# A change to a kernel

A Trainium2 kernel in raw Bass. Each change is traced through the code before it is run; then its result is given, and at the end why.

## The inputs

From the reference program:

~~~python
kernel_name = 'mk_hybrid_d1_jaxref_r8_39ab5f'
~~~

The reference program's inputs, by name, type and shape:

~~~text
L0_attn_a_content: float32 [4, 1024, 128]
L0_attn_a_Wq: float32 [128, 128]
L0_attn_a_Wk: float32 [128, 128]
L0_attn_a_Wv: float32 [128, 128]
L0_attn_b_w_qkv: float32 [384, 128]
L0_attn_b_w_out: float32 [128, 128]
L0_attn_b_b_out: float32 [128]
L0_ffn_router_w: float32 [128, 8]
L0_ffn_expert_bias: float32 [8]
L0_ffn_w1: float32 [8, 128, 128]
L0_ffn_w2: float32 [8, 128, 128]
L0_ffn_w3: float32 [8, 128, 128]
L0_ffn_sw1: float32 [128, 128]
L0_ffn_sw2: float32 [128, 128]
L0_ffn_sw3: float32 [128, 128]
~~~

## The kernel

This version passes the check below. Parts that the changes do not touch are left out, as marked.

~~~python
from contextlib import ExitStack
import numpy as np
import concourse.bass as bass
from concourse import mybir
F32 = mybir.dt.float32
BF16 = mybir.dt.bfloat16
F32R = mybir.dt.float32r
ALU = mybir.AluOpType
ACT = mybir.ActivationFunctionType
AX = mybir.AxisListType
P = 128
B = 4
S = 1024
D = 128
HD = 8
NG = 4
GH = 4
GR = GH * HD
NT = S // P
TILES = B * NT
CHUNK = 512
CT = CHUNK // P
CHUNKS = B * S // CHUNK
HALVES = S // CHUNK
E = 8
NE = E + 1
PRODUCTS = 3
ROWS = PRODUCTS * HD
MAXROW = ROWS
TILE_ROWS = 32
LIMBS = 2
SLOTS = 4
HEADS = NG * GH
EPS = 1e-5
SCALE = float(HD) ** -0.5
DMA = 16
GROUPS = B * NG
UNITS = NT * HALVES * 2
BLOCKS = HALVES * NT
EXPS = BLOCKS * GH
STEPS = GROUPS * UNITS
EXP_HEADS = (2, 3, 0, 1)
FFN_UNITS = HALVES * NE
LAYER_UNITS = B * FFN_UNITS
PROB_SLOTS = 4
E_BANKS = 3
WEIGH_LAG = 2
SUMS_AT = 6
A_LEAD = 44
B_LEAD = 96
B_RATE = 0.9
RELOAD = 10
LOADS = 2 * GH
ONE, TWO = "one bank", "two banks"
RING = {"turn": ONE, "v": ONE, "logits": ONE, "h1": ONE, "y": ONE, "exp": ONE, "oturn": ONE, "omix": ONE,
        "qk": TWO, "scores": TWO, "maxima": TWO, "sums": TWO, "h3": TWO}
class Buffers:
    pass
def heads_of(unit):
    pair = unit % 2
    return 2 * pair, 2 * pair + 1
def tile_half_of(unit):
    return divmod(unit % UNITS // 2, HALVES)
def group_of(n):
    return n // GROUPS, n % GROUPS // NG, n % NG
def masked_after(n):
    return n < GROUPS
# ... lines 68 to 78 left out
def diagonal(blk):
    return masked_after(blk // BLOCKS) and blk % BLOCKS % NT // CT == blk % BLOCKS // NT
def spread(work, first, last):
    out = {}
    for i, item in enumerate(work):
        out.setdefault(first + i * (last - first) // max(len(work), 1), []).append(item)
    return out
def normed(layer, c):
    return [("stats", layer, c), ("apply", layer, c)]
def projected(layer, c):
    uses = 2 if layer == 2 else 1
    return ([("turn", layer, c)] + [("qk", layer, c, use) for use in range(uses)]
            + [("v", layer, c), ("store", layer, c)])
def prepared(layer, c):
    return normed(layer, c) + [("turn", layer, c), ("logits", layer, c)]
def scores_of(unit):
    items = [("scores", unit)]
    if unit % UNITS == 1 and unit % STEPS > 1:
        items.append(("maxima", unit // UNITS - 1))
    if unit % STEPS == STEPS - 1:
        items.append(("maxima", unit // UNITS))
    return items
def attention(layer, lead, rate, side):
    base = layer * GROUPS
    at = {}
    for unit in range(lead, STEPS):
        n = unit // UNITS
        step = int((unit - lead) / rate)
        if n >= SLOTS and rate < 1:
            step = max(step, UNITS * (n - SLOTS + 1) + RELOAD)
        at.setdefault(step, []).append(unit)
    items = []
    for step in range(STEPS):
        blk, part = divmod(step + layer * STEPS, 2)
        n = blk // BLOCKS
        if step % UNITS == 0:
            following = n + SLOTS - 1
            if n > base and following < base + GROUPS:
                items.append(("load", following))
        for unit in at.get(step, ()):
            items += scores_of(unit + layer * STEPS)
        if step % UNITS == SUMS_AT and n > base:
            items.append(("sums", n - 1))
        items += side.get(step, [])
        for k in range(2):
            items.append(("exp", blk, part * 2 + k))
            whole = blk + 1 - WEIGH_LAG - base * BLOCKS
            if part and not k and whole > 0 and whole % NT == 0:
                items.append(("copy", *divmod(whole // NT - 1 + base * HALVES, HALVES)))
        if part and diagonal(blk):
            items.append(("mask", blk))
        if blk >= WEIGH_LAG + base * BLOCKS:
            items.append(("weigh", blk - WEIGH_LAG, part))
    last = (base + GROUPS) * BLOCKS
    for blk in range(last - WEIGH_LAG, last):
        items += [("weigh", blk, 0), ("weigh", blk, 1)]
    items += [("copy", base + GROUPS - 1, HALVES - 1), ("sums", base + GROUPS - 1)]
    return items
def feed_forward(layer, side):
    first = layer // 2 * LAYER_UNITS
    items = [("h1", first), ("h3", first)]
    for k in range(LAYER_UNITS):
        items += side.get(k, [])
        if k + 1 < LAYER_UNITS:
            items += [("h1", first + k + 1), ("h3", first + k + 1)]
        items.append(("y", first + k))
        if layer == 3 and k % NE == NE - 1:
            items.append(("out", k // NE))
    return items
def add_side(side, more):
    for at, items in more.items():
        side.setdefault(at, []).extend(items)
def make_plan():
    plan = []
    for c in range(4):
        plan += normed(0, c) + projected(0, c)
        if c == 1:
            plan += [("load", n) for n in range(SLOTS)] + [("wsplit",)]
    rest = [item for c in range(4, CHUNKS) for item in normed(0, c) + projected(0, c)]
    side = spread(rest, 0, A_LEAD - 4)
    for unit in range(A_LEAD):
        plan += scores_of(unit) + side.get(unit, [])
    side = {}
    for b in range(2):
        for h in range(HALVES):
            add_side(side, spread(prepared(1, b * HALVES + h), (b + 1) * NG * UNITS + SUMS_AT + 4 + 8 * h,
                                  (b + 1) * NG * UNITS + SUMS_AT + 12 + 8 * h))
    add_side(side, {STEPS - 30: [("chain", 1, 0)], STEPS - 20: [("chain", 1, 1)], 60: [("bweights",)]})
    plan += attention(0, A_LEAD, 1.0, side)
    side = {}
    for b in range(2, B):
        at = (b - 1) * FFN_UNITS
        for h in range(HALVES):
            add_side(side, spread(prepared(1, b * HALVES + h), at + 1 + 4 * h, at + 5 + 4 * h))
        add_side(side, {at + 11: [("chain", 1, b)]})
    late = []
    for c in range(CHUNKS):
        work = normed(2, c) + projected(2, c)
        at = (c + 1) * NE + 1
        if at + 6 < LAYER_UNITS:
            add_side(side, spread(work, at, at + 6))
        else:
            late += work
        if c == 1:
            add_side(side, {at + 7: [("load", GROUPS + n) for n in range(SLOTS)]})
    begin = 2 * NE + 14
    for unit in range(B_LEAD):
        at = begin + unit * (LAYER_UNITS - begin) // B_LEAD
        add_side(side, {at: scores_of(unit + STEPS)})
    plan += feed_forward(1, side)
    side = spread(late, 2, 42)
    for b in range(B - 1):
        begin = (b + 1) * NG * UNITS + SUMS_AT + 2
        mixing = [item for h in range(HALVES) for item in (("oturn", b * HALVES + h), ("omix", b * HALVES + h))]
        add_side(side, spread(mixing, begin, begin + 16))
        if b < 2:
            for h in range(HALVES):
                add_side(side, spread(prepared(3, b * HALVES + h), begin + 20 + 8 * h, begin + 28 + 8 * h))
    add_side(side, {STEPS - 30: [("chain", 3, 0)], STEPS - 20: [("chain", 3, 1)]})
    plan += attention(1, B_LEAD, B_RATE, side)
    side = {}
    add_side(side, spread([item for h in range(HALVES) for item in (("oturn", 6 + h), ("omix", 6 + h))], 2, 8))
    for b in range(2, B):
        at = (b - 1) * FFN_UNITS
        for h in range(HALVES):
            add_side(side, spread(prepared(3, b * HALVES + h), at + 1 + 4 * h, at + 5 + 4 * h))
        add_side(side, {at + 11: [("chain", 3, b)]})
    plan += feed_forward(3, side)
    return plan
class Counts:
    def __init__(self, plan):
        self.uses = {ONE: {}, TWO: {}}
        self.kind = {}
        for item in plan:
# ... lines 213 to 217 left out
        self.turns, self.scaled = {}, {}
        for item in plan:
# ... lines 220 to 224 left out
        for item in plan:
# ... lines 226 to 228 left out
    def use(self, *item):
        return self.uses[RING[item[0]]][item]
    def nth(self, *item):
        return self.kind[item[0]][item]
    def readers_of_turn(self, t):
        item = next(item for item, k in self.turns.items() if k == t)
        if item[0] == "oturn":
            return [("omix", item[1])]
        _, layer, c = item
        if layer % 2:
            return [("logits", layer, c)]
        return [("qk", layer, c, 1 if layer == 2 else 0), ("v", layer, c)]
def allocate(nc, ctx):
    m = Buffers()
    def sb(name, shape, dt=F32):
        return ctx.enter_context(nc.sbuf_tensor(name, shape, dt))
# ... lines 245 to 257 left out
    m.stats = sb("stats", [P, 2, CT, 6])
    m.mv = sb("mv", [P, 2, CT, 2])
    m.shifted = sb("shifted", [P, 2, CT])
    m.mean = sb("mean", [P, TILES])
    m.rstd = sb("rstd", [P, TILES])
    m.expo = sb("expo", [P, CT])
    m.xn = sb("xn", [P, 2, CHUNK])
    m.xt = sb("xt", [P, 2, CHUNK])
    m.x_hi, m.x_lo = (sb(name, [P, 2, S], F32R) for name in ("x_hi", "x_lo"))
    m.limbs = sb("limbs", [P, LIMBS, 2 * CHUNK], F32R)
    m.prod_c = sb("prod_c", [P, 2 * CHUNK])
    m.prod_s = sb("prod_s", [P, 2 * CHUNK])
# ... lines 270 to 288 left out
    m.logits = sb("logits", [P, 2, NT, E])
# ... lines 290 to 292 left out
    ps_one = ctx.enter_context(nc.psum_tensor("ps_one", [P, 2, CHUNK], F32))
    ps_two = ctx.enter_context(nc.psum_tensor("ps_two", [P, 2, 2 * CHUNK], F32))
    ps_sum = ctx.enter_context(nc.psum_tensor("ps_sum", [P, 2, CHUNK], F32))
# ... lines 296 to 298 left out
    m.qk_rows = nc.dram_tensor("qk_rows", (B, 2, PRODUCTS, P, S), F32R, kind="Internal").ap()
    return m
def signals(nc, ctx):
    s = Buffers()
    def sem(name):
        return ctx.enter_context(nc.semaphore(name))
    s.x_loaded = [sem(f"x_loaded{b}") for b in range(B)]
    s.a_weights, s.raw_weights, s.b_weights, s.other_weights = (
        sem(f"{k}_weights") for k in ("a", "raw", "b", "other"))
    s.cleared, s.constants, s.w_high, s.w_split = (sem(k) for k in ("cleared", "constants", "w_high", "w_split"))
    s.moments, s.stats_done, s.stats_kept, s.shifted, s.rstd_done, s.xn_done = (
        sem(k) for k in ("moments", "stats_done", "stats_kept", "shifted", "rstd_done", "xn_done"))
    s.filled = {ONE: sem("filled_one"), TWO: sem("filled_two")}
    s.freed = {ONE: sem("freed_one"), TWO: sem("freed_two")}
    s.x_low, s.product, s.rotated, s.high, s.low = (sem(k) for k in ("x_low", "product", "rotated", "high", "low"))
    s.stored = sem("stored")
    s.group_loaded = [sem(f"group_loaded{slot}") for slot in range(SLOTS)]
    s.combined, s.split, s.max_loaded = (sem(k) for k in ("combined", "split", "max_loaded"))
    s.masked, s.weighed, s.acc_copied, s.acc_cleared = (
        sem(k) for k in ("masked", "weighed", "acc_copied", "acc_cleared"))
    s.inverted, s.headed = (sem(k) for k in ("inverted", "headed"))
    s.silu_done, s.added = sem("silu_done"), sem("added")
    s.biased = sem("biased")
    s.step, s.exped, s.gated = (sem(k) for k in ("step", "exped", "gated"))
    s.put = sem("put")
    return s
def tile_cols(tile):
    return slice(tile * D, (tile + 1) * D)
def chunk_cols(c):
    return slice(c * CHUNK, (c + 1) * CHUNK)
def half_slot(c):
    return c // HALVES % 2, slice(c % HALVES * CHUNK, (c % HALVES + 1) * CHUNK)
def ffn_unit(k):
    c, e = divmod(k % LAYER_UNITS, NE)
    return 1 + k // LAYER_UNITS * 2, c, e
def sync_program(sp, m, s, a, out, plan, counts):
    def first_loads():
        def x_load(b):
            sp.dma_start(m.x[:, b * NT * D:(b + 1) * NT * D].rearrange("p (t d) -> p t d", d=D),
                         a["x"][b, :, :].rearrange("(t p) d -> p t d", p=P)).then_inc(s.x_loaded[b], DMA)
        x_load(0)
        for dst, src in ((m.w_q[:, 0, 0, :], a["a_wq"]), (m.w_q[:, 1, 0, :], a["a_wk"]), (m.w_v[:, :], a["a_wv"])):
            sp.dma_start(dst, src).then_inc(s.a_weights, DMA)
        for b in range(1, B):
            x_load(b)
        for n, (routed, shared) in enumerate((("w1", "sw1"), ("w3", "sw3"))):
            sp.dma_start(m.raw_w13[:, n, 0:E, :], a[routed].rearrange("e i o -> i e o")).then_inc(s.raw_weights, DMA)
            sp.dma_start(m.raw_w13[:, n, E, :], a[shared]).then_inc(s.raw_weights, DMA)
        sp.dma_start(m.w2[:, 0:E, :], a["w2"].rearrange("e i o -> i e o")).then_inc(s.other_weights, DMA)
        sp.dma_start(m.w2[:, E, :], a["sw2"]).then_inc(s.other_weights, DMA)
        for dst, src in ((m.w_out[:, :], a["b_wout"]), (m.b_out[:, :], a["b_bias"].partition_broadcast(P)),
                         (m.w_router[:, :], a["router"]), (m.e_bias[:, :], a["e_bias"].partition_broadcast(P))):
            sp.dma_start(dst, src).then_inc(s.other_weights, DMA)
    def b_weights():
        last = ("qk", 0, CHUNKS - 1, 0), ("v", 0, CHUNKS - 1)
        for item in last:
            sp.wait_ge(s.filled[RING[item[0]]], counts.use(*item) + 1)
        for dst, src in ((m.w_q[:, 0, 0, :], a["b_wq"]), (m.w_q[:, 1, 0, :], a["b_wk"]),
                         (m.w_q[:, 0, 1, :], a["b_wq_swapped"]), (m.w_q[:, 1, 1, :], a["b_wk_swapped"]),
                         (m.w_v[:, :], a["b_wv"]), (m.rope[:, :, :], a["rope"])):
            sp.dma_start(dst, src).then_inc(s.b_weights, DMA)
    def store(layer, c):
        b, h = divmod(c, HALVES)
        n = counts.nth("store", layer, c)
        for limb, done in ((0, s.high), (1, s.low)):
            sp.wait_ge(done, n + 1)
            for i, order in enumerate(((0, 0, 1), (0, 1, 0))):
                for row in range(PRODUCTS):
                    if order[row] == limb:
                        sp.dma_start(m.qk_rows[b, i, row, :, h * CHUNK:(h + 1) * CHUNK].bitcast(F32),
                                     m.limbs[:, limb, i * CHUNK:(i + 1) * CHUNK].bitcast(F32)).then_inc(s.stored, DMA)
    def load(n):
        layer, b, g = group_of(n)
        sp.wait_ge(s.stored, DMA * 2 * PRODUCTS * (counts.nth("store", layer * 2, b * HALVES + 1) + 1))
        if n >= SLOTS:
            last = ("exp", (n - SLOTS + 1) * BLOCKS - 1, GH - 1)
            sp.wait_ge(s.filled[ONE], counts.use(*last) + 1)
        for i, dst in enumerate((m.qx, m.kx)):
            for h in range(GH):
                sp.dma_start(dst[TILE_ROWS * h:TILE_ROWS * h + ROWS, n % SLOTS, :].bitcast(F32),
                             m.qk_rows[b, i, :, g * GR + h:(g + 1) * GR:GH, :].bitcast(F32)
                             ).then_inc(s.group_loaded[n % SLOTS], DMA)
    def load_maxima(n):
        for limb in range(LIMBS):
            sp.wait_ge(s.split, LIMBS * n + limb + 1)
            for h in range(GH):
                row = TILE_ROWS * h + MAXROW + limb
                sp.dma_start(m.qx[row:row + 1, n % SLOTS, :].bitcast(F32).rearrange("p (t q) -> p t q", q=P),
                             m.mlimbs[h * NT:(h + 1) * NT, limb, :].bitcast(F32)).then_inc(s.max_loaded, DMA)
    def store_out(c):
        b, h = divmod(c, HALVES)
        sp.wait_ge(s.added, counts.scaled[("y", LAYER_UNITS + (c + 1) * NE - 1)] + 1)
        rows = out[b, h * CHUNK:(h + 1) * CHUNK, :].rearrange("(t p) d -> p t d", p=P)
        sp.dma_start(rows, m.x[:, chunk_cols(c)].rearrange("p (t d) -> p t d", d=D)).then_inc(s.put, DMA)
    first_loads()
    for kind, *of in plan:
# ... lines 395 to 402 left out
        elif kind == "out":
            store_out(*of)
    sp.wait_ge(s.put, DMA * CHUNKS)
    sp.wait_ge(s.a_weights, DMA * 3)
    sp.wait_ge(s.b_weights, DMA * 6)
    sp.wait_ge(s.raw_weights, DMA * 4)
    sp.wait_ge(s.other_weights, DMA * 6)
def pool_program(pool, m, s, plan, counts):
    def clear():
# ... lines 412 to 426 left out
    def split_weights():
        pool.wait_ge(s.raw_weights, DMA * 4)
        for n in range(2):
            pool.tensor_scalar(m.w_hi[:, n, :, :], m.raw_w13[:, n, :, :], 1.0, 0.0, ALU.mult, ALU.add
                               ).then_inc(s.w_high, 1)
            pool.wait_ge(s.w_high, n + 1)
            pool.tensor_tensor(m.w_lo[:, n, :, :], m.raw_w13[:, n, :, :], m.w_hi[:, n, :, :].bitcast(F32),
                               ALU.subtract).then_inc(s.w_split, 1)
    def deviations(layer, c):
        i = counts.nth("stats", layer, c)
        pool.wait_ge(s.stats_kept, i + 1)
        if i >= 2:
            pool.wait_ge(s.rstd_done, i - 1)
        pool.tensor_scalar(m.shifted[:, i % 2, :], m.mv[:, i % 2, :, 1], EPS, 0.0, ALU.add, ALU.add
                           ).then_inc(s.shifted, 1)
        pool.wait_ge(s.shifted, i + 1)
        pool.tensor_tensor(m.rstd[:, c * CT:(c + 1) * CT], m.shifted[:, i % 2, :], m.expo[:, :], ALU.pow
                           ).then_inc(s.rstd_done, 1)
    def apply(layer, c):
        i = counts.nth("apply", layer, c)
        pool.wait_ge(s.rstd_done, counts.nth("stats", layer, c) + 1)
        if i >= 2:
            turned = [item for item in counts.turns if item[0] == "turn"][i - 2]
            pool.wait_ge(s.filled[ONE], counts.use(*turned) + 1)
        for t in range(CT):
            tile = c * CT + t
            last = pool.tensor_scalar(m.xn[:, i % 2, t * P:(t + 1) * P], m.x[:, tile_cols(tile)],
                                      m.mean[:, tile:tile + 1], m.rstd[:, tile:tile + 1], ALU.subtract, ALU.mult)
        last.then_inc(s.xn_done, 1)
    def low_of_x(layer, c):
        slot, cols = half_slot(c)
        t = counts.turns[("turn", layer, c)]
        pool.wait_ge(s.freed[ONE], counts.use("turn", layer, c) + 1)
        pool.tensor_tensor(m.x_lo[:, slot, cols], m.xt[:, t % 2, :], m.x_hi[:, slot, cols].bitcast(F32),
                           ALU.subtract).then_inc(s.x_low, 1)
    def rotate(layer, c):
        pool.wait_ge(s.product, c + 1)
        pool.tensor_tensor(m.prod_c[:, :], m.prod_c[:, :], m.prod_s[:, :], ALU.add).then_inc(s.rotated, 1)
        n = counts.nth("store", layer, c)
        pool.wait_ge(s.high, n + 1)
        pool.tensor_tensor(m.limbs[:, 1, :], m.prod_c[:, :], m.limbs[:, 0, :].bitcast(F32), ALU.subtract
                           ).then_inc(s.low, 1)
    def split_max(n):
        pool.wait_ge(s.freed[TWO], counts.use("maxima", n) + 1)
        if n:
            pool.wait_ge(s.max_loaded, DMA * LIMBS * GH * n)
        pool.tensor_scalar(m.mlimbs[:, 0, :], m.turned_max[:, :], 1.0, 0.0, ALU.mult, ALU.add).then_inc(s.split, 1)
        pool.wait_ge(s.split, LIMBS * n + 1)
        pool.tensor_tensor(m.mlimbs[:, 1, :], m.turned_max[:, :], m.mlimbs[:, 0, :].bitcast(F32), ALU.subtract
                           ).then_inc(s.split, 1)
    def mask(blk):
        d = counts.nth("mask", blk)
        pool.wait_ge(s.freed[ONE], counts.use("exp", blk, GH - 1) + 1)
        if d >= 2:
            earlier = [item for item in counts.kind["mask"]][d - 2][1]
            pool.wait_ge(s.weighed, earlier + 1)
        at = blk % CT * P
        pool.tensor_tensor(m.pdiag[:, d % 2, :, :], m.probs[:, blk % PROB_SLOTS, :, at:at + P],
                           m.causal[:, :].unsqueeze(1).to_broadcast([P, GH, P]), ALU.mult).then_inc(s.masked, 1)
    def add_heads(n):
        _, b, g = group_of(n)
        cols = m.x[:, b * NT * D:(b + 1) * NT * D].rearrange("p (t d) -> p t d", t=NT)[:, :, g * GR:(g + 1) * GR]
        pool.wait_ge(s.freed[TWO], counts.use("sums", n) + 1)
        pool.tensor_tensor(cols, cols, m.heads[:, :, :, :].rearrange("p t h d -> p t (h d)"), ALU.add
                           ).then_inc(s.headed, 1)
    def add_scaled(item, c):
        i = counts.scaled[item]
        x = m.x[:, chunk_cols(c)]
        pool.wait_ge(s.freed[ONE], counts.use(*item) + 1)
        if i:
            pool.wait_ge(s.added, i)
        pool.tensor_tensor(x, x, m.scaled[:, i % 2, :], ALU.add).then_inc(s.added, 1)
    def add_bias(c):
        x = m.x[:, chunk_cols(c)].rearrange("p (t d) -> p t d", d=D)
        pool.wait_ge(s.added, counts.scaled[("y", (c + 1) * NE - 1)] + 1)
        pool.wait_ge(s.other_weights, DMA * 6)
        pool.wait_ge(s.xn_done, counts.nth("apply", 2, c) + 1)
        pool.wait_ge(s.stats_kept, counts.nth("stats", 2, c) + 1)
        pool.tensor_tensor(x, x, m.b_out[:, :].unsqueeze(1).to_broadcast([P, CT, D]), ALU.add).then_inc(s.biased, 1)
    clear()
    for item in plan:
        kind, *of = item
        if kind == "wsplit":
            split_weights()
        elif kind == "stats":
            deviations(*of)
        elif kind == "apply":
            apply(*of)
            if of[0] == 2:
                add_bias(of[1])
        elif kind == "turn" and of[0] % 2:
            low_of_x(*of)
        elif kind == "qk" and of[2] == 1:
            rotate(*of[:2])
        elif kind == "maxima":
            split_max(*of)
        elif kind == "mask":
            mask(*of)
        elif kind == "sums" and masked_after(of[0]):
            add_heads(*of)
# ... lines 527 to 531 left out
def scalar_program(act, m, s, plan, counts):
    def take(item):
        count = counts.use(*item)
        act.wait_ge(s.filled[ONE], count + 1)
        return m.one[count % E_BANKS]
    def turn(item):
        bank = take(item)
        t = counts.turns[item]
        if t >= 2:
            for reader in counts.readers_of_turn(t - 2):
                act.wait_ge(s.filled[RING[reader[0]]], counts.use(*reader) + 1)
            done = [k for k in counts.turns if k[0] == "turn" and k[1] % 2 and counts.turns[k] <= t - 2]
            if done:
                act.wait_ge(s.x_low, len(done))
        if item[0] == "oturn" or item[1] % 2 == 0:
            act.activation(m.xt[:, t % 2, :], bank, ACT.Copy).then_inc(s.freed[ONE], 1)
            return
        layer, c = item[1:]
        act.activation(m.xt[:, t % 2, :], bank, ACT.Copy)
        slot, cols = half_slot(c)
        before = layer // 2 * LAYER_UNITS + (c // HALVES - 1) * FFN_UNITS - 1
        if before >= 0:
            act.wait_ge(s.filled[TWO], counts.use("h3", before) + 1)
        act.activation(m.x_hi[:, slot, cols], bank, ACT.Copy).then_inc(s.freed[ONE], 1)
    def high_limb(layer, c, use):
        n = counts.nth("store", layer, c)
        if n:
            act.wait_ge(s.stored, DMA * 2 * PRODUCTS * n)
        if layer == 0:
            count = counts.use("qk", layer, c, use)
            act.wait_ge(s.filled[TWO], count + 1)
            source = m.two[count % 2]
        else:
            act.wait_ge(s.rotated, c + 1)
            source = m.prod_c[:, :]
        act.activation(m.limbs[:, 0, :], source, ACT.Copy).then_inc(s.high, 1)
    def values(layer, c):
        bank = take(("v", layer, c)).rearrange("p (t n d h) -> p t n h d", t=CT, n=NG, h=GH)
        act.wait_ge(s.constants, 1)
        if layer == 2:
            act.wait_ge(s.weighed, GROUPS * BLOCKS)
        for n in range(NG):
            last = act.activation(m.vg[:, c * CT:(c + 1) * CT, n * GH:(n + 1) * GH, 0:HD], bank[:, :, n, :, :], ACT.Copy)
        last.then_inc(s.freed[ONE], 1)
# ... lines 576 to 584 left out
    def copy_sums(n, half):
        act.wait_ge(s.weighed, BLOCKS * n + NT * (half + 1))
        if n:
            act.wait_ge(s.filled[TWO], counts.use("sums", n - 1) + 1)
        act.activation(m.sums[:, half * CHUNK:(half + 1) * CHUNK], m.acc, ACT.Copy).then_inc(s.acc_copied, 1)
    def keep_logits(layer, c):
        bank = take(("logits", layer, c))
        b, h = divmod(c, HALVES)
        chains = [item for item in counts.kind["chain"] if item[2] % 2 == b % 2 and
                  counts.nth(*item) < counts.nth("chain", layer, b)]
        if chains:
            act.wait_ge(s.gated, counts.nth(*chains[-1]) + 1)
        act.activation(m.logits[:, b % 2, h * CT:(h + 1) * CT, :].rearrange("p t e -> p (t e)"), bank[:, 0:CT * E],
                       ACT.Copy).then_inc(s.freed[ONE], 1)
    def chain_exp(layer, b):
        i = counts.nth("chain", layer, b)
        act.wait_ge(s.step, CHAIN * i + 2)
        act.activation(m.room[:, 0, :, :], m.room[:, 0, :, :], ACT.Exp).then_inc(s.exped, 1)
    def gate_silu(k):
        bank = take(("h1", k))
        if k >= 2:
            act.wait_ge(s.freed[TWO], counts.use("h3", k - 2) + 1)
        act.activation(m.silu[:, k % 2, :], bank, ACT.Silu).then_inc(s.silu_done, 1)
        act.wait_ge(s.silu_done, k + 1)
        act.sem_inc(s.freed[ONE], 1)
    def scale(item):
        bank = take(item)
        layer, c, e = ffn_unit(item[1])
        i = counts.scaled[item]
        act.wait_ge(s.gated, counts.nth("chain", layer, c // HALVES) + 1)
        act.wait_ge(s.constants, 1)
        if i >= 2:
# ... lines 617 to 621 left out
    def mixed(item):
        bank = take(item)
        i = counts.scaled[item]
        if i >= 2:
            act.wait_ge(s.added, i - 1)
        act.activation(m.scaled[:, i % 2, :], bank, ACT.Copy).then_inc(s.freed[ONE], 1)
    for item in plan:
        kind, *of = item
        if kind in ("turn", "oturn"):
            turn(item)
        elif kind == "qk" and of[2] == (1 if of[0] == 2 else 0):
            high_limb(*of)
        elif kind == "v":
            values(*of)
        elif kind == "exp":
            exponent(*of)
        elif kind == "copy":
            copy_sums(*of)
# ... lines 640 to 649 left out
CHAIN = 19
def vector_program(dve, m, s, plan, counts):
    def take(item):
        count = counts.use(*item)
        dve.wait_ge(s.filled[TWO], count + 1)
        return m.two[count % 2]
    def statistics(layer, c):
        i = counts.nth("stats", layer, c)
        b = c // HALVES
        if layer == 0:
            dve.wait_ge(s.x_loaded[b], DMA)
        elif layer == 1:
            dve.wait_ge(s.headed, (b + 1) * NG)
        elif layer == 2:
            dve.wait_ge(s.added, counts.scaled[("y", (c + 1) * NE - 1)] + 1)
        else:
            dve.wait_ge(s.added, counts.scaled[("omix", c)] + 1)
        if i >= 2:
            dve.wait_ge(s.rstd_done, i - 1)
        for t in range(CT):
            dve.bn_stats(m.stats[:, i % 2, t, :], m.x[:, tile_cols(c * CT + t)]).then_inc(s.moments, 1)
        dve.wait_ge(s.moments, (i + 1) * CT)
        for t in range(CT):
            dve.bn_aggr(m.mv[:, i % 2, t, :], m.stats[:, i % 2, t, :]).then_inc(s.stats_done, 1)
        dve.wait_ge(s.stats_done, (i + 1) * CT)
        applied = [item for item in counts.kind["apply"] if item[2] == c and item[1] < layer]
        if applied:
            dve.wait_ge(s.xn_done, counts.nth(*applied[-1]) + 1)
        dve.tensor_copy(m.mean[:, c * CT:(c + 1) * CT], m.mv[:, i % 2, :, 0]).then_inc(s.stats_kept, 1)
    def low_limb(layer, c):
        ps = take(("qk", layer, c, 0))
        dve.wait_ge(s.high, counts.nth("store", layer, c) + 1)
        dve.tensor_tensor(m.limbs[:, 1, :], ps, m.limbs[:, 0, :].bitcast(F32), ALU.subtract).then_inc(s.low, 1)
        dve.wait_ge(s.low, counts.nth("store", layer, c) + 1)
        dve.sem_inc(s.freed[TWO], 1)
    def rope_product(layer, c, use):
        ps = take(("qk", layer, c, use))
        dve.wait_ge(s.b_weights, DMA * 6)
        n = counts.nth("store", layer, c)
        if c and use == 0:
            dve.wait_ge(s.low, n)
        if c and use:
            dve.wait_ge(s.rotated, c)
        h = c % HALVES
        table = m.rope[:, use, h * CHUNK:(h + 1) * CHUNK].unsqueeze(1).to_broadcast([P, 2, CHUNK])
        dst = m.prod_s if use else m.prod_c
        dve.tensor_tensor(dst[:, :].rearrange("p (i n) -> p i n", i=2), ps.rearrange("p (i n) -> p i n", i=2), table,
                          ALU.mult).then_inc(s.freed[TWO], 1)
        if use:
            dve.wait_ge(s.freed[TWO], counts.use("qk", layer, c, use) + 1)
            dve.sem_inc(s.product, 1)
    def take_max(unit):
        ps = take(("scores", unit))
        i, half = tile_half_of(unit)
        first = heads_of(unit)[0] * NT + i
        dve.tensor_reduce(m.negmax[:, unit // UNITS % 2, half, first:first + NT + 1:NT],
                          ps.rearrange("p (h k) -> p h k", h=2), AX.X, ALU.max, negate=True
                          ).then_inc(s.freed[TWO], 1)
    def combine(n):
        last = counts.use("scores", (n + 1) * UNITS - 1)
        dve.wait_ge(s.freed[TWO], last + 1)
        if n:
            dve.wait_ge(s.split, LIMBS * n)
        dve.tensor_tensor(m.lowest[:, :], m.negmax[:, n % 2, 0, :], m.negmax[:, n % 2, 1, :], ALU.min
                          ).then_inc(s.combined, 1)
    def copy_max(n):
        ps = take(("maxima", n))
        dve.tensor_copy(m.turned_max[:, :], ps[0:GH * NT, 0:P]).then_inc(s.freed[TWO], 1)
    def finish(n):
        ps = take(("sums", n))
        _, b, g = group_of(n)
        src = ps.rearrange("p (t h r) -> p t h r", t=NT, h=GH)
        dve.reciprocal(m.recip[:, :, :, :], src[:, :, :, HD:HD + 1]).then_inc(s.inverted, 1)
        dve.wait_ge(s.inverted, n + 1)
        if masked_after(n):
            if n:
                dve.wait_ge(s.headed, n)
            dst = m.heads[:, :, :, :]
        else:
            if b >= 2:
                dve.wait_ge(s.filled[ONE], counts.use("oturn", (b - 2) * HALVES + 1) + 1)
            dst = m.attn[:, b % 2, :].rearrange("p (t n h d) -> p t n h d", t=NT, n=NG, h=GH)[:, :, g, :, :]
        dve.tensor_tensor(dst, src[:, :, :, 0:HD], m.recip[:, :, :, :].to_broadcast([P, NT, GH, HD]), ALU.mult
                          ).then_inc(s.freed[TWO], 1)
    def gated_hidden(k):
        ps = take(("h3", k))
        dve.wait_ge(s.silu_done, k + 1)
        if k >= 2:
            dve.wait_ge(s.filled[ONE], counts.use("y", k - 2) + 1)
        dve.tensor_tensor(m.hid[:, k % 2, :], m.silu[:, k % 2, :], ps[:, 0:CHUNK], ALU.mult).then_inc(s.freed[TWO], 1)
    def chain(layer, b):
        i = counts.nth("chain", layer, b)
        logits = m.logits[:, b % 2, :, :]
        prob, sel, eq, hot, sel2, hot2 = (m.room[:, n, :, :] for n in range(6))
        small, rank = m.small, m.rank[:, :, :]
        done = [CHAIN * i]
        def wide(k):
            return small[:, k, :].unsqueeze(2).to_broadcast([P, NT, E])
        def then(ins):
            done[0] += 1
            ins.then_inc(s.step, 1)
            dve.wait_ge(s.step, done[0])
        last = ("logits", layer, b * HALVES + 1)
        dve.wait_ge(s.freed[ONE], counts.use(*last) + 1)
# ... lines 754 to 773 left out
        dve.sem_inc(s.gated, 1)
    dve.memset(m.acc, 0.0).then_inc(s.acc_cleared, 1)
    for item in plan:
        kind, *of = item
        if kind == "stats":
            statistics(*of)
        elif kind == "qk":
            if of[0] == 0:
                low_limb(*of[:2])
            else:
                rope_product(*of)
        elif kind == "scores":
            take_max(*of)
        elif kind == "maxima":
            combine(*of)
            copy_max(*of)
        elif kind == "sums":
            finish(*of)
        elif kind == "h3":
            gated_hidden(*of)
        elif kind == "chain":
            chain(*of)
def tensor_program(pe, m, s, plan, counts):
    def bank_of(item):
        count = counts.use(*item)
        if count >= E_BANKS:
            pe.wait_ge(s.freed[ONE], count - E_BANKS + 1)
        return m.one[count % E_BANKS]
    def slot_of(item):
        count = counts.use(*item)
        if count >= 2:
            pe.wait_ge(s.freed[TWO], count - 1)
        return m.two[count % 2]
    def turn(layer, c):
        i = counts.nth("apply", layer, c)
        pe.wait_ge(s.xn_done, i + 1)
        bank = bank_of(("turn", layer, c))
        for t in range(CT):
            last = pe.transpose(bank[:, t * P:(t + 1) * P], m.xn[:, i % 2, t * P:(t + 1) * P], m.ident[:, :])
        last.then_inc(s.filled[ONE], 1)
    def turn_heads(c):
        b, h = divmod(c, HALVES)
        pe.wait_ge(s.freed[TWO], counts.use("sums", GROUPS + (b + 1) * NG - 1) + 1)
        bank = bank_of(("oturn", c))
        for t in range(CT):
            tile = h * CT + t
            last = pe.transpose(bank[:, t * P:(t + 1) * P], m.attn[:, b % 2, tile * D:(tile + 1) * D], m.ident[:, :])
        last.then_inc(s.filled[ONE], 1)
    def queries_keys(layer, c, use):
        t = counts.turns[("turn", layer, c)]
        pe.wait_ge(s.freed[ONE], counts.use("turn", layer, c) + 1)
        pe.wait_ge(s.b_weights if layer else s.a_weights, DMA * (6 if layer else 3))
        slot = slot_of(("qk", layer, c, use))
        for i in range(2):
            last = pe.matmul(slot[:, i * CHUNK:(i + 1) * CHUNK], m.w_q[:, i, use, :], m.xt[:, t % 2, :],
                             start=True, stop=True)
        last.then_inc(s.filled[TWO], 1)
    def values(layer, c):
        t = counts.turns[("turn", layer, c)]
        bank = bank_of(("v", layer, c))
        for k in range(CT):
            last = pe.matmul(bank[:, k * D:(k + 1) * D], m.xt[:, t % 2, k * P:(k + 1) * P], m.w_v[:, :],
                             start=True, stop=True, skip_group_check=True)
        last.then_inc(s.filled[ONE], 1)
# ... lines 838 to 850 left out
    def turn_max(n):
        pe.wait_ge(s.combined, n + 1)
        slot = slot_of(("maxima", n))
        pe.transpose(slot[0:GH * NT, 0:P], m.lowest[:, :], m.ident[:, :]).then_inc(s.filled[TWO], 1)
    def turn_sums(n):
        pe.wait_ge(s.acc_copied, HALVES * (n + 1))
        slot = slot_of(("sums", n))
        for t in range(NT):
            last = pe.transpose(slot[:, t * P:(t + 1) * P], m.sums[:, t * P:(t + 1) * P], m.ident[:, :])
        last.then_inc(s.filled[TWO], 1)
# ... lines 861 to 863 left out
        rows = slice(TILE_ROWS * h, TILE_ROWS * h + MAXROW + LIMBS)
# ... lines 865 to 879 left out
        for k, (kind, q0, q1) in enumerate(pieces_of(n, j, half, part)):
# ... lines 881 to 900 left out
    def hidden(k, w, dst):
        layer, c, e = ffn_unit(k)
        slot, cols = half_slot(c)
        x_hi, x_lo = m.x_hi[:, slot, cols], m.x_lo[:, slot, cols]
        for i, (weights, x) in enumerate(((m.w_hi, x_hi), (m.w_hi, x_lo), (m.w_lo, x_hi))):
            last = pe.matmul(dst, weights[:, w, e, :], x, start=i == 0, stop=i == 2)
        return last
    def first_hidden(k):
        layer, c, e = ffn_unit(k)
        pe.wait_ge(s.x_low, counts.nth("logits", layer, c) + 1)
        pe.wait_ge(s.w_split, 2)
        hidden(k, 0, bank_of(("h1", k))).then_inc(s.filled[ONE], 1)
    def second_hidden(k):
        hidden(k, 1, slot_of(("h3", k))[:, 0:CHUNK]).then_inc(s.filled[TWO], 1)
# ... lines 915 to 923 left out
    def mix_heads(c):
        t = counts.turns[("oturn", c)]
        pe.wait_ge(s.freed[ONE], counts.use("oturn", c) + 1)
        bank = bank_of(("omix", c))
        for k in range(CT):
            last = pe.matmul(bank[:, k * D:(k + 1) * D], m.xt[:, t % 2, k * P:(k + 1) * P], m.w_out[:, :],
                             start=True, stop=True, skip_group_check=True)
        last.then_inc(s.filled[ONE], 1)
# ... lines 932 to 962 left out
    plan = make_plan()
    counts = Counts(plan)
# ... lines 965 to 969 left out
        def _(sp):
            sync_program(sp, m, s, a, out, plan, counts)
        @block.gpsimd
        def _(pool):
            pool_program(pool, m, s, plan, counts)
        @block.scalar
        def _(act):
            scalar_program(act, m, s, plan, counts)
        @block.vector
        def _(dve):
            vector_program(dve, m, s, plan, counts)
        @block.tensor
        def _(pe):
            tensor_program(pe, m, s, plan, counts)
# ... lines 984 to 998 left out
def _rope_tables():
    half = HD // 2
    inv = (1.0 / 10000.0 ** (np.arange(0, HD, 2, dtype=np.float32) / np.float32(HD))).astype(np.float32)
    angle = (np.arange(S, dtype=np.float32)[:, None] * inv[None, :]).astype(np.float32).astype(np.float64)
    cos, sin = np.cos(angle).T, np.sin(angle).T
    rows = np.stack([np.concatenate([cos, cos]), np.concatenate([-sin, sin])])
    rows = np.broadcast_to(rows[:, None, :, None, :], (2, NG, 2 * half, GH, S)).reshape(2, P, S)
    return np.ascontiguousarray(rows.transpose(1, 0, 2)).astype(np.float32)
def kernel(**inputs):
# ... lines 1008 to 1012 left out
    args = {k[3:]: nc.dram_tensor(k, v.shape, F32, kind="ExternalInput").ap() for k, v in arrays.items()}
    out = nc.dram_tensor("out_dram", (B, S, D), F32, kind="ExternalOutput").ap()
# ... lines 1015 to 1018 left out
~~~

## The check

Each version is built for the chip and then run in the instruction-level simulator with its race detector on. The run must end, and the outputs must be finite and agree with the reference within bounds. A version can fail by a data race, a semaphore race, a deadlock, NaN or inf, wrong values, a read of memory that it has not written, or a refusal by the build. The simulator fills memory that was never written with NaN and refuses most reads of bytes that still belong to an earlier tile. The race detector takes semaphore waits and drains, with what follows from them, as order. Queue order serves between TensorE's matmuls and transposes, except in the row-tile case below; on another engine it does not order a compute instruction's write after an earlier compute instruction's read, whatever the distance. It also counts as data races, when nothing orders them, two engines on one PSUM bank and 32-partition quadrant, reads included; two matmuls from different row tiles of one tiling mode into one bank and quadrant; and two Pool instructions in which different Q7 cores both read or both write the same 16 partitions, the cores being counted from each operand's start partition. A wait on an engine's compute instruction covers its earlier compute instructions. Most reads of SBUF or PSUM bytes last written under another tensor's name are refused, padding included.

## Change 1, to the kernel above

~~~diff
--- before.py
+++ after.py
@@ -51,6 +51,7 @@
 B_RATE = 0.9
 RELOAD = 10
 LOADS = 2 * GH
+STORES = 3
 ONE, TWO = "one bank", "two banks"
 RING = {"turn": ONE, "v": ONE, "logits": ONE, "h1": ONE, "y": ONE, "exp": ONE, "oturn": ONE, "omix": ONE,
         "qk": TWO, "scores": TWO, "maxima": TWO, "sums": TWO, "h3": TWO}
@@ -83,20 +84,29 @@
     for i, item in enumerate(work):
         out.setdefault(first + i * (last - first) // max(len(work), 1), []).append(item)
     return out
-def normed(layer, c):
-    return [("stats", layer, c), ("apply", layer, c)]
-def projected(layer, c):
-    uses = 2 if layer == 2 else 1
-    return ([("turn", layer, c)] + [("qk", layer, c, use) for use in range(uses)]
-            + [("v", layer, c), ("store", layer, c)])
-def prepared(layer, c):
-    return normed(layer, c) + [("turn", layer, c), ("logits", layer, c)]
+def staged(at, *stages):
+    out = {}
+    for later, item in stages:
+        out.setdefault(at + later, []).append(item)
+    return out
+def projected_a(c):
+    return [("stats", 0, c), ("apply", 0, c), ("turn", 0, c), ("qk", 0, c, 0),
+            ("v", 0, c), ("store", 0, c)]
+def projected_b(c, at, pace):
+    stages = (("stats", 2, c), ("apply", 2, c), None, ("turn", 2, c), ("qk", 2, c, 0), ("qk", 2, c, 1),
+              ("rotate", 2, c), ("v", 2, c), ("high", 2, c), ("low", 2, c), ("store", 2, c))
+    return staged(at, *((int(k * pace), item) for k, item in enumerate(stages) if item))
+def prepared(layer, c, at, pace):
+    stages = (("stats", layer, c), ("apply", layer, c), None, None, ("turn", layer, c), None, ("logits", layer, c))
+    return staged(at, *((int(k * pace), item) for k, item in enumerate(stages) if item))
+def mixed_heads(c, at):
+    return staged(at, (0, ("oturn", c)), (3, ("omix", c)))
 def scores_of(unit):
     items = [("scores", unit)]
     if unit % UNITS == 1 and unit % STEPS > 1:
         items.append(("maxima", unit // UNITS - 1))
-    if unit % STEPS == STEPS - 1:
-        items.append(("maxima", unit // UNITS))
+    if unit % UNITS == UNITS - 1:
+        items.append(("combine", unit // UNITS))
     return items
 def attention(layer, lead, rate, side):
     base = layer * GROUPS
@@ -107,6 +117,7 @@
         if n >= SLOTS and rate < 1:
             step = max(step, UNITS * (n - SLOTS + 1) + RELOAD)
         at.setdefault(step, []).append(unit)
+    add_side(side, {max(at) + 1: [("maxima", base + GROUPS - 1)]})
     items = []
     for step in range(STEPS):
         blk, part = divmod(step + layer * STEPS, 2)
@@ -150,59 +161,61 @@
         side.setdefault(at, []).extend(items)
 def make_plan():
     plan = []
-    for c in range(4):
-        plan += normed(0, c) + projected(0, c)
-        if c == 1:
-            plan += [("load", n) for n in range(SLOTS)] + [("wsplit",)]
-    rest = [item for c in range(4, CHUNKS) for item in normed(0, c) + projected(0, c)]
-    side = spread(rest, 0, A_LEAD - 4)
+    for c in range(2):
+        plan += projected_a(c)
+    plan += [("load", 0)]
+    rest = [("load", 1)]
+    for c in range(2, CHUNKS):
+        rest += projected_a(c)
+        rest += {2: [("load", 2)], 3: [("load", 3), ("wsplit",)]}.get(c, [])
+    side = spread(rest, 1, A_LEAD - 4)
     for unit in range(A_LEAD):
         plan += scores_of(unit) + side.get(unit, [])
-    side = {}
+    side = {60: [("bweights",)]}
     for b in range(2):
         for h in range(HALVES):
-            add_side(side, spread(prepared(1, b * HALVES + h), (b + 1) * NG * UNITS + SUMS_AT + 4 + 8 * h,
-                                  (b + 1) * NG * UNITS + SUMS_AT + 12 + 8 * h))
-    add_side(side, {STEPS - 30: [("chain", 1, 0)], STEPS - 20: [("chain", 1, 1)], 60: [("bweights",)]})
+            add_side(side, prepared(1, b * HALVES + h, (b + 1) * NG * UNITS + SUMS_AT + 5 + 4 * h, 2))
+    add_side(side, {STEPS - 30: [("chain", 1, 0)], STEPS - 20: [("chain", 1, 1)]})
     plan += attention(0, A_LEAD, 1.0, side)
     side = {}
     for b in range(2, B):
         at = (b - 1) * FFN_UNITS
         for h in range(HALVES):
-            add_side(side, spread(prepared(1, b * HALVES + h), at + 1 + 4 * h, at + 5 + 4 * h))
-        add_side(side, {at + 11: [("chain", 1, b)]})
+            add_side(side, prepared(1, b * HALVES + h, at + 1 + 4 * h, 0.7))
+        add_side(side, {at + 12: [("chain", 1, b)]})
     late = []
     for c in range(CHUNKS):
-        work = normed(2, c) + projected(2, c)
         at = (c + 1) * NE + 1
-        if at + 6 < LAYER_UNITS:
-            add_side(side, spread(work, at, at + 6))
+        if at + 9 < LAYER_UNITS:
+            add_side(side, projected_b(c, at, 0.8))
         else:
-            late += work
+            late.append(c)
         if c == 1:
-            add_side(side, {at + 7: [("load", GROUPS + n) for n in range(SLOTS)]})
+            add_side(side, {at + 9: [("load", GROUPS + n) for n in range(SLOTS)]})
     begin = 2 * NE + 14
     for unit in range(B_LEAD):
         at = begin + unit * (LAYER_UNITS - begin) // B_LEAD
         add_side(side, {at: scores_of(unit + STEPS)})
     plan += feed_forward(1, side)
-    side = spread(late, 2, 42)
+    side = {}
+    for i, c in enumerate(late):
+        add_side(side, projected_b(c, 4 + 20 * i, 2))
     for b in range(B - 1):
-        begin = (b + 1) * NG * UNITS + SUMS_AT + 2
-        mixing = [item for h in range(HALVES) for item in (("oturn", b * HALVES + h), ("omix", b * HALVES + h))]
-        add_side(side, spread(mixing, begin, begin + 16))
-        if b < 2:
-            for h in range(HALVES):
-                add_side(side, spread(prepared(3, b * HALVES + h), begin + 20 + 8 * h, begin + 28 + 8 * h))
+        begin = (b + 1) * NG * UNITS + SUMS_AT + 4
+        for h in range(HALVES):
+            add_side(side, mixed_heads(b * HALVES + h, begin + 2 * h))
+            if b < 2:
+                add_side(side, prepared(3, b * HALVES + h, begin + 10 + 4 * h, 2))
     add_side(side, {STEPS - 30: [("chain", 3, 0)], STEPS - 20: [("chain", 3, 1)]})
     plan += attention(1, B_LEAD, B_RATE, side)
     side = {}
-    add_side(side, spread([item for h in range(HALVES) for item in (("oturn", 6 + h), ("omix", 6 + h))], 2, 8))
+    for h in range(HALVES):
+        add_side(side, mixed_heads(6 + h, 2 + h))
     for b in range(2, B):
         at = (b - 1) * FFN_UNITS
         for h in range(HALVES):
-            add_side(side, spread(prepared(3, b * HALVES + h), at + 1 + 4 * h, at + 5 + 4 * h))
-        add_side(side, {at + 11: [("chain", 3, b)]})
+            add_side(side, prepared(3, b * HALVES + h, at + 1 + 4 * h, 0.7))
+        add_side(side, {at + 12: [("chain", 3, b)]})
     plan += feed_forward(3, side)
     return plan
 class Counts:
@@ -302,6 +315,7 @@
     s = Buffers()
     def sem(name):
         return ctx.enter_context(nc.semaphore(name))
+    s.x_first = [sem(f"x_first{h}") for h in range(HALVES)]
     s.x_loaded = [sem(f"x_loaded{b}") for b in range(B)]
     s.a_weights, s.raw_weights, s.b_weights, s.other_weights = (
         sem(f"{k}_weights") for k in ("a", "raw", "b", "other"))
@@ -311,7 +325,7 @@
     s.filled = {ONE: sem("filled_one"), TWO: sem("filled_two")}
     s.freed = {ONE: sem("freed_one"), TWO: sem("freed_two")}
     s.x_low, s.product, s.rotated, s.high, s.low = (sem(k) for k in ("x_low", "product", "rotated", "high", "low"))
-    s.stored = sem("stored")
+    s.stored = [sem(f"stored{h}") for h in range(HALVES)]
     s.group_loaded = [sem(f"group_loaded{slot}") for slot in range(SLOTS)]
     s.combined, s.split, s.max_loaded = (sem(k) for k in ("combined", "split", "max_loaded"))
     s.masked, s.weighed, s.acc_copied, s.acc_cleared = (
@@ -326,8 +340,14 @@
     return slice(tile * D, (tile + 1) * D)
 def chunk_cols(c):
     return slice(c * CHUNK, (c + 1) * CHUNK)
+def limb_slot(m, layer, c):
+    if layer == 0 and c % 2:
+        return tuple(buf[:, :].bitcast(F32R) for buf in (m.prod_c, m.prod_s))
+    return m.limbs[:, 0, :], m.limbs[:, 1, :]
 def half_slot(c):
     return c // HALVES % 2, slice(c % HALVES * CHUNK, (c % HALVES + 1) * CHUNK)
+def early(layer, c):
+    return layer == 0 and c < 4
 def ffn_unit(k):
     c, e = divmod(k % LAYER_UNITS, NE)
     return 1 + k // LAYER_UNITS * 2, c, e
@@ -336,7 +356,10 @@
         def x_load(b):
             sp.dma_start(m.x[:, b * NT * D:(b + 1) * NT * D].rearrange("p (t d) -> p t d", d=D),
                          a["x"][b, :, :].rearrange("(t p) d -> p t d", p=P)).then_inc(s.x_loaded[b], DMA)
-        x_load(0)
+        for h in range(HALVES):
+            sp.dma_start(m.x[:, chunk_cols(h)].rearrange("p (t d) -> p t d", d=D),
+                         a["x"][0, h * CHUNK:(h + 1) * CHUNK, :].rearrange("(t p) d -> p t d", p=P)
+                         ).then_inc(s.x_first[h], DMA)
         for dst, src in ((m.w_q[:, 0, 0, :], a["a_wq"]), (m.w_q[:, 1, 0, :], a["a_wk"]), (m.w_v[:, :], a["a_wv"])):
             sp.dma_start(dst, src).then_inc(s.a_weights, DMA)
         for b in range(1, B):
@@ -360,16 +383,17 @@
     def store(layer, c):
         b, h = divmod(c, HALVES)
         n = counts.nth("store", layer, c)
-        for limb, done in ((0, s.high), (1, s.low)):
-            sp.wait_ge(done, n + 1)
-            for i, order in enumerate(((0, 0, 1), (0, 1, 0))):
-                for row in range(PRODUCTS):
-                    if order[row] == limb:
-                        sp.dma_start(m.qk_rows[b, i, row, :, h * CHUNK:(h + 1) * CHUNK].bitcast(F32),
-                                     m.limbs[:, limb, i * CHUNK:(i + 1) * CHUNK].bitcast(F32)).then_inc(s.stored, DMA)
+        rows = m.qk_rows[b].rearrange("c r p s -> (c r) p s")[:, :, h * CHUNK:(h + 1) * CHUNK].bitcast(F32)
+        high, low = (limb.bitcast(F32).rearrange("p (c s) -> p c s", c=2) for limb in limb_slot(m, layer, c))
+        sp.wait_ge(s.high, n + 1)
+        for r in (slice(0, 4, 3), slice(1, 6, 4)):
+            sp.dma_start(rows[r].rearrange("k p s -> p k s"), high).then_inc(s.stored[h], DMA)
+        sp.wait_ge(s.low, n + 1)
+        sp.dma_start(rows[2:5:2].rearrange("k p s -> p k s"), low).then_inc(s.stored[h], DMA)
     def load(n):
         layer, b, g = group_of(n)
-        sp.wait_ge(s.stored, DMA * 2 * PRODUCTS * (counts.nth("store", layer * 2, b * HALVES + 1) + 1))
+        for h in range(HALVES):
+            sp.wait_ge(s.stored[h], DMA * STORES * (counts.nth("store", layer * 2, b * HALVES + h) // HALVES + 1))
         if n >= SLOTS:
             last = ("exp", (n - SLOTS + 1) * BLOCKS - 1, GH - 1)
             sp.wait_ge(s.filled[ONE], counts.use(*last) + 1)
@@ -462,6 +486,7 @@
     def rotate(layer, c):
         pool.wait_ge(s.product, c + 1)
         pool.tensor_tensor(m.prod_c[:, :], m.prod_c[:, :], m.prod_s[:, :], ALU.add).then_inc(s.rotated, 1)
+    def low_limb(layer, c):
         n = counts.nth("store", layer, c)
         pool.wait_ge(s.high, n + 1)
         pool.tensor_tensor(m.limbs[:, 1, :], m.prod_c[:, :], m.limbs[:, 0, :].bitcast(F32), ALU.subtract
@@ -510,14 +535,16 @@
             split_weights()
         elif kind == "stats":
             deviations(*of)
-        elif kind == "apply":
+        elif kind == "apply" and not early(*of):
             apply(*of)
             if of[0] == 2:
                 add_bias(of[1])
         elif kind == "turn" and of[0] % 2:
             low_of_x(*of)
-        elif kind == "qk" and of[2] == 1:
-            rotate(*of[:2])
+        elif kind == "rotate":
+            rotate(*of)
+        elif kind == "low":
+            low_limb(*of)
         elif kind == "maxima":
             split_max(*of)
         elif kind == "mask":
@@ -553,18 +580,19 @@
         if before >= 0:
             act.wait_ge(s.filled[TWO], counts.use("h3", before) + 1)
         act.activation(m.x_hi[:, slot, cols], bank, ACT.Copy).then_inc(s.freed[ONE], 1)
-    def high_limb(layer, c, use):
+    def high_limb(layer, c):
         n = counts.nth("store", layer, c)
-        if n:
-            act.wait_ge(s.stored, DMA * 2 * PRODUCTS * n)
+        held = n - 2 if layer == 0 else n - 1
+        if held >= 0:
+            act.wait_ge(s.stored[held % HALVES], DMA * STORES * (held // HALVES + 1))
         if layer == 0:
-            count = counts.use("qk", layer, c, use)
+            count = counts.use("qk", layer, c, 0)
             act.wait_ge(s.filled[TWO], count + 1)
             source = m.two[count % 2]
         else:
             act.wait_ge(s.rotated, c + 1)
             source = m.prod_c[:, :]
-        act.activation(m.limbs[:, 0, :], source, ACT.Copy).then_inc(s.high, 1)
+        act.activation(limb_slot(m, layer, c)[0], source, ACT.Copy).then_inc(s.high, 1)
     def values(layer, c):
         bank = take(("v", layer, c)).rearrange("p (t n d h) -> p t n h d", t=CT, n=NG, h=GH)
         act.wait_ge(s.constants, 1)
@@ -629,8 +657,8 @@
         kind, *of = item
         if kind in ("turn", "oturn"):
             turn(item)
-        elif kind == "qk" and of[2] == (1 if of[0] == 2 else 0):
-            high_limb(*of)
+        elif kind == "high" or (kind == "qk" and of[0] == 0):
+            high_limb(*of[:2])
         elif kind == "v":
             values(*of)
         elif kind == "exp":
@@ -657,7 +685,7 @@
         i = counts.nth("stats", layer, c)
         b = c // HALVES
         if layer == 0:
-            dve.wait_ge(s.x_loaded[b], DMA)
+            dve.wait_ge(s.x_loaded[b] if b else s.x_first[c], DMA)
         elif layer == 1:
             dve.wait_ge(s.headed, (b + 1) * NG)
         elif layer == 2:
@@ -679,15 +707,19 @@
     def low_limb(layer, c):
         ps = take(("qk", layer, c, 0))
         dve.wait_ge(s.high, counts.nth("store", layer, c) + 1)
-        dve.tensor_tensor(m.limbs[:, 1, :], ps, m.limbs[:, 0, :].bitcast(F32), ALU.subtract).then_inc(s.low, 1)
+        high, low = limb_slot(m, layer, c)
+        dve.tensor_tensor(low, ps, high.bitcast(F32), ALU.subtract).then_inc(s.low, 1)
         dve.wait_ge(s.low, counts.nth("store", layer, c) + 1)
         dve.sem_inc(s.freed[TWO], 1)
     def rope_product(layer, c, use):
         ps = take(("qk", layer, c, use))
         dve.wait_ge(s.b_weights, DMA * 6)
         n = counts.nth("store", layer, c)
-        if c and use == 0:
+        if use == 0:
             dve.wait_ge(s.low, n)
+            if c == 0:
+                for h in range(HALVES):
+                    dve.wait_ge(s.stored[h], DMA * STORES * n // HALVES)
         if c and use:
             dve.wait_ge(s.rotated, c)
         h = c % HALVES
@@ -712,6 +744,17 @@
             dve.wait_ge(s.split, LIMBS * n)
         dve.tensor_tensor(m.lowest[:, :], m.negmax[:, n % 2, 0, :], m.negmax[:, n % 2, 1, :], ALU.min
                           ).then_inc(s.combined, 1)
+    def apply(layer, c):
+        i = counts.nth("apply", layer, c)
+        dve.wait_ge(s.rstd_done, counts.nth("stats", layer, c) + 1)
+        if i >= 2:
+            turned = [item for item in counts.turns if item[0] == "turn"][i - 2]
+            dve.wait_ge(s.filled[ONE], counts.use(*turned) + 1)
+        for t in range(CT):
+            tile = c * CT + t
+            last = dve.tensor_scalar(m.xn[:, i % 2, t * P:(t + 1) * P], m.x[:, tile_cols(tile)],
+                                     m.mean[:, tile:tile + 1], m.rstd[:, tile:tile + 1], ALU.subtract, ALU.mult)
+        last.then_inc(s.xn_done, 1)
     def copy_max(n):
         ps = take(("maxima", n))
         dve.tensor_copy(m.turned_max[:, :], ps[0:GH * NT, 0:P]).then_inc(s.freed[TWO], 1)
@@ -777,15 +820,17 @@
         kind, *of = item
         if kind == "stats":
             statistics(*of)
+        elif kind == "apply" and early(*of):
+            apply(*of)
+        elif kind == "qk" and of[0] == 0:
+            low_limb(*of[:2])
         elif kind == "qk":
-            if of[0] == 0:
-                low_limb(*of[:2])
-            else:
-                rope_product(*of)
+            rope_product(*of)
         elif kind == "scores":
             take_max(*of)
+        elif kind == "combine":
+            combine(*of)
         elif kind == "maxima":
-            combine(*of)
             copy_max(*of)
         elif kind == "sums":
             finish(*of)
~~~

### Trace

1. Hunks in order.
- `STORES = 3`: three DMAs per stored chunk.
- Plan helpers: `staged`, `projected_a`, `projected_b`, `prepared`, `mixed_heads`; new items `rotate`, `high`, `low`, `combine`.
- `scores_of`, `attention`: `combine` at the last unit of a group; the last `maxima` of a layer goes to `max(at) + 1`.
- `make_plan`: new positions.
- Semaphores: `x_first[2]`, `stored[2]`.
- `limb_slot`: odd layer-0 chunks use `prod_c`/`prod_s` as limbs. `early`: layer 0, c < 4.
- SP: x batch 0 in two loads; `store` in three DMAs; `load` waits on both `stored`.
- Pool: `rotate` split from `low_limb`; early applies skipped.
- ACT: `high_limb` waits on `stored[held % HALVES]`.
- DVE: `x_first` wait, slot limbs, rope waits, `apply`, separate `combine`.

2. Row mapping of `store`. The old orders (0,0,1) and (0,1,0) give merged rows H H L H L H. `slice(0, 4, 3)` is rows 0,3, `slice(1, 6, 4)` is 1,5, `rows[2:5:2]` is 2,4. In each pair the first row belongs to i=0 and the second to i=1, matching `"p (c s) -> p c s"`. Both sides are [128, 2, 512]. Stepped slices with a ceiling count already occur: `first:first + NT + 1:NT` must give 2. The descriptors per engine are few, far below 65,535. All six rows are right.

3. Does `stored[h]` mix increments of two stores? Layer 0: n=c, store 0 on `stored[0]` up to 48; store 2 waits `s.high` 3, whose activation waits `stored[0]` >= 48 (held=0). c=7: held=5, `stored[1]` >= 144. Layer 2: n=8, held=7, `stored[1]` >= 192; n=9, held=8, `stored[0]` >= 240. For n=8, store 6 on `stored[0]` must be over: `rope_product(2,0,0)` waits both at 16\*3\*8//2 = 192, then `product`, `rotated`, `high`. So each semaphore is full before it is raised again. This meets the Trainium skill's DMA-engine rule that only the full increment means the data landed, and that in-flight DMAs sharing a semaphore must not fill one another's count. `load` for layer 2, b=0 asks 8//2+1 = 5 and 9//2+1 = 5, that is 240 each. Right.

4. Reuse of limbs. c=1 writes `prod_c` and `prod_s`, c=2 `limbs` after store 0, c=3 prod after store 1. The low write by DVE waits `s.high`, so it inherits ACT's wait. In layer 2, `high` n waits store n-1; Pool's `low` waits `high`. The first rope write to `prod_c` comes after both 192 waits, and `prod_s` follows on the same queue after those waits. Closed by `dve.wait_ge(s.stored[h], DMA * STORES * n // HALVES)`.

5. Rope chain for c > 0. Use 0 overwrites `prod_c`; last readers are ACT `high` and Pool `low` of c-1, and `dve.wait_ge(s.low, n)` covers both since `low` waited `high`. Use 1 overwrites `prod_s` after `rotated` >= c. Pool `low` reads what Pool `rotate` wrote, ordered through `rotated`, `high`. In the plan, pace 0.8 gives offsets stats 0, apply 0, turn 2, qk 3 and 4, rotate 4, v 5, high 6, low 7, store 8; the next chunk starts at 9. Late chunks are 6 and 7 (at = 64 gives 73, not < 72), bases 4 and 24 with pace 2: low of c=6 at 22, qk of c=7 at 32. No item waits on a later one here.

6. `limb_slot` types: `prod_c[:, :].bitcast(F32R)` is the same tensor name and 4 bytes wide; ACT writes rounded values, DVE subtracts the `bitcast(F32)` view, and SP reads it as F32. The low operand mix is one PSUM, one SBUF, so the single-PSUM-input rule holds.

7. Early apply on DVE. It reads `mean` written by DVE: Pool waits `stats_kept`, then raises `rstd_done`, on which DVE waits, so the write is covered. `xn` slot i%2: i=2 waits `filled` for turn 0. `xn_done` now has two incrementers: DVE for 0..3, Pool from 4. Can Pool's fifth come before DVE's fourth? Pool's apply 4 follows `deviations(0, 4)`, which waits `stats_kept` 5; that DVE copy is after apply 3 on DVE, and a wait on a compute instruction covers earlier compute instructions of its engine. Ordered. Pool's slot 0 reuse waits turn 2 on PE, which followed DVE's write. Later overwrites of `mean` wait `xn_done`, and of `rstd` wait a later `stats_kept`.

8. x loads: chunks 0 and 1 wait `x_first[c]`; c=2.. wait `x_loaded[b]`, b >= 1. `x_loaded[0]` has no printed waiter left.

9. Does apply order equal turn order, as `counts.turns[...][i - 2]` needs? FFN, b=2: `prepared` base 19: applies (1,4) then (2,1) at 19, turns in the same order at 21; (1,5) apply 23, turn 25. b=3: base 28 with c=2, same pattern. Attention: applies 141, 145, turns 147, 151. B: applies 150, 154, turns 156, 160; late turns at 10, 30. Consistent.

10. Two `xt` slots: turn (1,5) at 25 needs logits (1,4), at 23. Turns at 30 need v(2,1), at 24, and logits (1,5), at 27. `oturn` 138 and 140, `omix` 141 and 143, next turn 156. At the end of layer 2, `oturn` 2 and 3, `omix` 5 and 6, next `prepared` 19. `x_hi` for b=2 waits h3 of unit 17, before 21. No cycle.

11. Data order: layer 1 stats at 139 follow `sums` 3 at 134. Layer 2 stats at k=(c+1)\*9+1 follow y (c+1)\*9-1. `load` 16..19 at 28 follow store (2,1) at 27 and precede scores at 32. Chain at at+12 follows logits at at+9. `load(0)` follows stores 0 and 1, and `load(1)` precedes unit 32.

12. `combine`. n at unit 32n+31; `maxima` n-1 at 32n+1 is earlier, so `split >= 2n` can be met. `lowest` is overwritten after the transpose of n-1 that `split` implies. `negmax[n % 2]` is rewritten by group n+2 only after `combine` n+1, whose `split` wait covers `combine` n. `turned_max` is rewritten after that same wait. The last maxima: A max step 467, so 468; B 461, so 462; group 15's exps start at 480. Nothing reads a stale maximum.

13. Left out: the dispatch lines of SP, ACT and PE in part, and the `Counts` lines. `stats` and `store` are already items outside `RING`, so unlisted kinds exist; no printed line rejects new ones.

14. Weighing: no fault found. The riskiest access is the layer-2 reuse of `prod_c`/`prod_s` after layer-0 stores, closed by the two 192 waits; next is `xn_done` with two incrementers, closed by `stats_kept`. The forecast is that the version will pass.

Verdict before the run: it passes the check (chance of passing: 83 in 100).

### Result

The version passed the check. It also gave the right result on a Trainium2 chip.

## Why change 1 passed

A near version failed with a semaphore race:

~~~text
SemaphoreRace: DVE (I-9409) waits for semaphore $100 x_loaded0 >= 16, which can be met by SP (I-52) (incremented it to 16) and also by SP (I-53) (incremented it to 32): on hardware the wait may pass after either.
~~~

From that version to this one (the hunks that bear on the fault; 10 others are left out):

~~~diff
--- before.py
+++ after.py
@@ -316,4 +316,5 @@
     def sem(name):
         return ctx.enter_context(nc.semaphore(name))
+    s.x_first = [sem(f"x_first{h}") for h in range(HALVES)]
     s.x_loaded = [sem(f"x_loaded{b}") for b in range(B)]
     s.a_weights, s.raw_weights, s.b_weights, s.other_weights = (
@@ -359,5 +360,5 @@
             sp.dma_start(m.x[:, chunk_cols(h)].rearrange("p (t d) -> p t d", d=D),
                          a["x"][0, h * CHUNK:(h + 1) * CHUNK, :].rearrange("(t p) d -> p t d", p=P)
-                         ).then_inc(s.x_loaded[0], DMA)
+                         ).then_inc(s.x_first[h], DMA)
         for dst, src in ((m.w_q[:, 0, 0, :], a["a_wq"]), (m.w_q[:, 1, 0, :], a["a_wk"]), (m.w_v[:, :], a["a_wv"])):
             sp.dma_start(dst, src).then_inc(s.a_weights, DMA)
@@ -684,5 +686,5 @@
         b = c // HALVES
         if layer == 0:
-            dve.wait_ge(s.x_loaded[b], DMA * (1 + c % HALVES) if b == 0 else DMA)
+            dve.wait_ge(s.x_loaded[b] if b else s.x_first[c], DMA)
         elif layer == 1:
             dve.wait_ge(s.headed, (b + 1) * NG)
~~~

The easiest place to break is the new split of batch 0. `first_loads` issues two DMAs with no wait between them, and chunk 0's `bn_stats` must start after the first alone.

The near version put both on `s.x_loaded[0]` and had DVE wait `DMA * (1 + c % HALVES)`, which is 16 for chunk 0 and 32 for chunk 1. The message names that pair: I-9409 waits for 16, and I-52 or I-53 can meet it. The deciding rule comes from the message, and the Trainium skill's DMA page says the same: two DMAs in flight must not share a semaphore on which a wait counts only one of them, because early engine completions of one fill the other's count.

Here each half raises its own semaphore, `.then_inc(s.x_first[h], DMA)`, and DVE waits `s.x_loaded[b] if b else s.x_first[c]` for 16. That value now means exactly one landed load. The kernel before the change loaded batch 0 with one DMA, `x_load(0)`, so a wait for 16 was unambiguous there.

The `stored` sharing is safe in the printed code: store n and store n+1 raise different semaphores, and the earlier store on a semaphore is waited out before that one is raised again, by `high_limb` or, for the first store of layer 2, by the two `stored` waits in `rope_product`.

The trace in hindsight. The forecast was right. Steps 3 and 8 decided it: step 3 applies the shared-semaphore rule to `stored`, while step 8 only records that chunks 0 and 1 wait `x_first[c]` and does not say why one semaphore for both loads would fail.

Step 9 is false: "b=3: base 28 with c=2". `at` is 36, so the base is 37, and the layer-2 chunk there is c=3 at (3+1)\*9+1 = 37; the order still agrees.

Step 10 is false: "Turns at 30 need v(2,1), at 24, and logits (1,5), at 27". The only turn there is (2,2), and two turns back is (2,1); logits (1,5) is needed by the next turn, at 39.

Step 13 rested on left-out dispatch and `Counts` lines; the pass settles that doubt.

To carry over. When one DMA is split into several that are issued without waits between them, check that each wait for a part has a semaphore only that part can raise, or that earlier increments have all landed before the next is issued.
